# A change to a kernel

A Trainium2 kernel in raw Bass. Each change is traced through the code before it is run; then its result is given, and at the end why.

## The inputs

From the reference program:

~~~python
kernel_name = 'mk_sandwich_d1_jaxref_r8_a41854'
_drawn_inputs = setup_inputs
def setup_inputs(seed: int=0):
    np.random.seed(seed)
    _w = jnp.asarray
    def _L0_attn_setup():
        import jax, jax.numpy as jnp
        import numpy as np
        from jax import lax
        D_MODEL = 128
        STATE_DIM = 64
        BATCH = 4
        SEQ_LEN = 1024
        def _cayley_eigenvalues(a_params, n):
            half = n // 2
            a_full = jnp.zeros((n,), dtype=a_params.dtype)
            a_full = a_full.at[1:half + 1].set(a_params)
            a_full = a_full.at[half + 1:].set(-a_params[::-1][:n - half - 1])
            a_hat = jnp.fft.fft(a_full)
            omega = jnp.imag(a_hat)
            ones = jnp.ones_like(omega)
            num = lax.complex(ones, -omega)
            den = lax.complex(ones, omega)
            return num / den
        key = jax.random.key(seed)
        k1, k2, k3, k4 = jax.random.split(key, 4)
        u = jax.random.normal(k1, (BATCH, SEQ_LEN, D_MODEL), dtype=jnp.float32)
        a_params = jax.random.normal(k2, (STATE_DIM // 2,), dtype=jnp.float32) * 0.1
        B_w = jax.random.normal(k3, (STATE_DIM, D_MODEL), dtype=jnp.float32) / np.sqrt(D_MODEL)
        C_w = jax.random.normal(k4, (D_MODEL, STATE_DIM), dtype=jnp.float32) / np.sqrt(STATE_DIM)
        D = jnp.ones((D_MODEL,), dtype=jnp.float32)
        return {'u': u, 'a_params': a_params, 'B_w': B_w, 'C_w': C_w, 'D': D}
    _L0_attn_in = _L0_attn_setup()
    def _L0_ffn_setup():
        import jax, jax.numpy as jnp
        import numpy as np
        B, S, H = (2, 128, 128)
        E, F = (8, 512)
        GATE_TEMP = 0.1
        key = jax.random.key(seed)
        ks = jax.random.split(key, 6)
        s_h = 1.0 / np.sqrt(H)
        s_f = 1.0 / np.sqrt(F)
        return {'hidden_states': jax.random.normal(ks[0], (B, S, H), dtype=jnp.float32), 'w_router': jax.random.normal(ks[1], (H, E), dtype=jnp.float32) * s_h, 'w_gating': jax.random.normal(ks[2], (H, E), dtype=jnp.float32) * s_h, 'w_gate': jax.random.normal(ks[3], (E, H, F), dtype=jnp.float32) * s_h, 'w_up': jax.random.normal(ks[4], (E, H, F), dtype=jnp.float32) * s_h, 'w_down': jax.random.normal(ks[5], (E, F, H), dtype=jnp.float32) * s_f}
    _L0_ffn_in = _L0_ffn_setup()
    _d = {'L0_attn_u': _L0_attn_in['u'], 'L0_attn_a_params': _L0_attn_in['a_params'], 'L0_attn_B_w': _L0_attn_in['B_w'], 'L0_attn_C_w': _L0_attn_in['C_w'], 'L0_attn_D': _L0_attn_in['D'], 'L0_ffn_w_router': _L0_ffn_in['w_router'], 'L0_ffn_w_gating': _L0_ffn_in['w_gating'], 'L0_ffn_w_gate': _L0_ffn_in['w_gate'], 'L0_ffn_w_up': _L0_ffn_in['w_up'], 'L0_ffn_w_down': _L0_ffn_in['w_down']}
    _x0 = _d['L0_attn_u']
    _d['L0_attn_u'] = jax.random.normal(jax.random.fold_in(jax.random.key(seed), 1), (16, 512, 128), dtype=_x0.dtype)
    del _x0
    return _d
def setup_inputs(seed=0):
    import zlib
    import numpy as np
    out = dict(_drawn_inputs(seed))
    spreads = {'L0_attn_D': (1.0, 0.2)}
    factors = {}
    for name, (base, spread) in spreads.items():
        noise = np.random.default_rng([zlib.crc32(name.encode()), seed]).standard_normal(out[name].shape)
        drawn = base * np.exp(spread * noise) if base else spread * noise
        out[name] = jnp.asarray(drawn.astype(out[name].dtype))
    for name, factor in factors.items():
        out[name] = (out[name] * factor).astype(out[name].dtype)
    return out
~~~

## The kernel

This version passes the check below. Parts that the changes do not touch are left out, as marked.

~~~python
from contextlib import ExitStack
import numpy as np
import concourse.bass as bass
from concourse import mybir
P = 128
NCHUNK, SEQ, D = 16, 512, 128
NT = SEQ // P
NS = 64
E, F = 8, 512
NB = F // P
UNITS = E * NB
WCOLS = 3 * F
LAG = 3
RING = 4
GATE_SHARP = 10.0
AHEAD = 4
PIECES = WCOLS // F
TENSOR_AT = {"turn_cw": 4, "turn_x": 5, "bu": 9, "turn_out": 10, "c": 15, "turn_y": 16, "turn_xe": 26,
             "logits": 27}
SCALAR_AT = {"cw_t": 3, "hi_x": 8, "du": 8, "hi_w": 13, "fin_a": 14, "fin_b": 15, "z_a": 18, "z_b": 18,
             "hi_xe": 26, "silus": 28}
VECTOR_AT = {"weights": 1, "stats_x": 1, "var_x": 2, "norm_x": 3, "lo_x": 7, "enter": 8, "scan": 9,
             "fin_stats": 10, "fin_var": 10, "fin_shift": 11, "leave": 12, "lo_w": 13, "y": 15, "stats_y": 16, "var_y": 16,
             "shift": 18, "stats_x1": 22, "var_x1": 22, "norm_x1": 24, "lo_xe": 26, "softmax": 27, "exps": 30,
             "products": 31}
GPSIMD_AT = {"rstd_x": 2, "fin_rstd": 11, "fin_add": 14, "rstd_y": 16, "residual": 18, "rstd_x1": 22}
LN_EPS = 1e-5
MIX_EPS = 1e-9
HALF = SEQ // 2
WARM = (13, 3, 6, 18, 3)
SPLIT_BEFORE = (8, 10)
SMALL = 32
PROJ = P + D + 2 * E
POOL_LO = (1, 3)
def on_pool(k):
    return k % 4 in POOL_LO
N_POOL_LO = sum(on_pool(k) for k in range(UNITS))
N_DVE_LO = UNITS - N_POOL_LO
def lo_count(k):
    return sum(on_pool(j) == on_pool(k) for j in range(k + 1))
def build(nc, x_in, proj_in, a_in, sines_in, d_in, wgate_in, wup_in, wdown_in, out):
    f32, f32r = mybir.dt.float32, mybir.dt.float32r
    ALU, ACT, AX = mybir.AluOpType, mybir.ActivationFunctionType, mybir.AxisListType
    x_tok = x_in.rearrange("b (j p) d -> b p j d", p=P)
    out_tok = out.rearrange("b (j p) d -> b p j d", p=P)
    wdown_v = wdown_in.rearrange("e (b p) h -> e p b h", p=P)
    cw_dram = nc.dram_tensor("cw_scratch", [2, E * NT, P], f32, kind="Internal").ap()
    with ExitStack() as ctx:
        def sb(name, shape, dt=f32):
            return ctx.enter_context(nc.sbuf_tensor(name, shape, dt))
        def ps(name):
            return ctx.enter_context(nc.psum_tensor(name, [P, SEQ], f32))
        def sem(name):
            return ctx.enter_context(nc.semaphore(name))
        ident = sb("ident", [P, P])
        half = sb("half", [P, NT])
# ... lines 57 to 64 left out
        hid_hi, hid_lo = sb("hid_hi", [P, RING, SEQ], f32r), sb("hid_lo", [P, RING, SEQ], f32r)
        cw_b = sb("cw_b", [P, 4, SEQ])
        y_part = sb("y_part", [P, 2, SEQ])
        acc = sb("acc", [P, 2, SEQ])
        act_hi, act_lo = sb("act_hi", [P, SEQ], f32r), sb("act_lo", [P, SEQ], f32r)
        x_sb, xn = sb("x_sb", [P, NT, D]), sb("xn", [P, NT, D])
        y_sb = sb("y_sb", [P, SEQ])
        v_sb, sum_sb = sb("v_sb", [P, SEQ]), sb("sum_sb", [P, SEQ])
        z_sb = sb("z_sb", [P, NT, D])
        x1 = sb("x1", [P, 2, NT, D])
        o_sb = sb("o_sb", [P, NT, D])
        trig = sb("trig", [P, SEQ])
        proj_hi, proj_lo = sb("proj_hi", [P, P + D], f32r), sb("proj_lo", [P, P + D], f32r)
        router = sb("router", [P, 2, 2 * E], f32r)
        a_col, sines = sb("a_col", [NS // 2, 1]), sb("sines", [NS // 2, P])
        d_col = sb("d_col", [P, 1])
        ang = sb("ang", [P, 8])
        low = sb("low", [P, 2, SMALL + 1])
        high = sb("high", [P, 2, 4])
        stats, mv = sb("stats", [P, NT, 6]), sb("mv", [P, NT, 2])
        var_eps, rstd, shift = sb("var_eps", [P, NT]), sb("rstd", [P, NT]), sb("shift", [P, NT])
        lg, e_neg, e_pos = (sb(n, [P, NT, 2, E]) for n in ("lg", "e_neg", "e_pos"))
# ... lines 87 to 89 left out
        cw_t = sb("cw_t", [E * NT, P])
        stats2, mv2 = sb("stats2", [P, NT, 6]), sb("mv2", [P, NT, 2])
# ... lines 92 to 95 left out
        n_ps = ps("n_ps")
# ... lines 97 to 102 left out
        mix_link = sem("mix_link")
        soft_link = sem("soft_link")
        var_ready, rstd_ready = sem("var_ready"), sem("rstd_ready")
        xn_ready, xn_turned = sem("xn_ready"), sem("xn_turned")
        act_hi_ready, act_lo_ready, du_ready = sem("act_hi_ready"), sem("act_lo_ready"), sem("du_ready")
        bu_ready, w_ready, mixed_ready, y_ready = sem("bu_ready"), sem("w_ready"), sem("mixed_ready"), sem("y_ready")
        y_turned, shift_ready, z_ready, x1_ready = sem("y_turned"), sem("shift_ready"), sem("z_ready"), sem("x1_ready")
        xe_turned, xe_hi_ready, xe_lo_ready = sem("xe_turned"), sem("xe_hi_ready"), sem("xe_lo_ready")
        logits_ready, raw_read, lg_ready, silus_ready = sem("logits_ready"), sem("raw_read"), sem("lg_ready"), sem("silus_ready")
        cw_ready, cw_turned, cw_t_ready = sem("cw_ready"), sem("cw_turned"), sem("cw_t_ready")
        xn_tile, z_tile, x1_tile, fin_tile = sem("xn_tile"), sem("z_tile"), sem("x1_tile"), sem("fin_tile")
        w_half, act_hi_half, warmed = sem("w_half"), sem("act_hi_half"), sem("warmed")
        g_done, u_done, gate_ready, hid_ready = sem("g_done"), sem("u_done"), sem("gate_ready"), sem("hid_ready")
        hi_ready, lo_dve, lo_pool = sem("hi_ready"), sem("lo_dve"), sem("lo_pool")
        down_done, part_ready, part_added = sem("down_done"), sem("part_ready"), sem("part_added")
        fin_link, fin_turned, fin_var, fin_rstd = sem("fin_link"), sem("fin_turned"), sem("fin_var"), sem("fin_rstd")
        fin_shift, fin_z, fin_ready = sem("fin_shift"), sem("fin_z"), sem("fin_ready")
        MIX_LINKS, SOFT_LINKS, FIN_LINKS, ADDS = 11, 8, 3, E - 1
        def for_chunks(body):
            for c in range(NCHUNK):
                body(c, c % 2, c == 0, c == NCHUNK - 1)
        block = ctx.enter_context(nc.Block())
        @block.sync
        def _(sp):
            def load_x(c):
                sp.dma_start(x_sb[:], x_tok[c]).then_inc(x_loaded, 16)
            def load_expert(e):
                if e >= 2:
                    sp.wait_ge(w_lo_done, PIECES * (e - 1))
                s = e % 2
                sp.dma_start(stage[:, s, 0:F], wgate_in[e]).then_inc(w_loaded[s], 16)
                sp.dma_start(stage[:, s, F:2 * F], wup_in[e]).then_inc(w_loaded[s], 16)
                sp.dma_start(stage[:, s, 2 * F:].rearrange("p (b h) -> p b h", b=NB),
                             wdown_v[e]).then_inc(w_loaded[s], 16)
            def store_cw(c, par):
                sp.wait_ge(cw_t_ready, c + 1)
                sp.dma_start(cw_dram[par], cw_t[:]).then_inc(cw_stored, 16)
            def spread_cw(c, par, e, first):
                if e == 0:
                    sp.wait_ge(cw_stored, 16 * (c + 1))
                if not (first and e < 4):
                    sp.wait_ge(part_ready, E * c + e - 3)
                row = cw_dram[par, e * NT:(e + 1) * NT, :].rearrange("j p -> (j p)")
                row = row.rearrange("(a t) -> a t", a=1).broadcast_to([P, SEQ])
                sp.dma_start(cw_b[:, e % 4, :], row).then_inc(cw_spread[e % 4], 16)
            def store_out(c):
                sp.wait_ge(fin_ready, c + 1)
                sp.dma_start(out_tok[c], o_sb[:]).then_inc(out_free, 16)
            sp.dma_start(a_col[:], a_in).then_inc(angle_loaded, 16)
            sp.dma_start(sines[:], sines_in).then_inc(angle_loaded, 16)
            load_x(0)
            sp.dma_start(proj[:], proj_in).then_inc(small_loaded, 16)
            sp.dma_start(d_col[:], d_in).then_inc(small_loaded, 16)
            for e in range(AHEAD + 2):
                load_expert(e)
            def body(c, par, first, last):
                if not last:
                    sp.wait_ge(x1_ready, c + 1)
                    load_x(c + 1)
                store_cw(c, par)
                for e in range(E):
                    spread_cw(c, par, e, first)
                    if e == 4 and not first:
                        store_out(c - 1)
                    if first and e + AHEAD + 2 < E:
                        load_expert(e + AHEAD + 2)
            for_chunks(body)
            store_out(NCHUNK - 1)
            sp.wait_ge(out_free, 16 * (NCHUNK + 1))
            sp.wait_ge(cw_stored, 16 * NCHUNK)
        @block.tensor
        def _(pe):
            def exact(dst, w_h, w_l, x_h, x_l, start=True, stop=True):
                nc.tensor.matmul(dst, w_h, x_h, start=start, stop=False)
                nc.tensor.matmul(dst, w_h, x_l, start=False, stop=False)
                return nc.tensor.matmul(dst, w_l, x_h, start=False, stop=stop)
            def turn(dst, src):
                for j in range(NT):
                    last = nc.tensor.transpose(dst[:, j * P:(j + 1) * P], src(j), ident[:])
                return last
            def turn_tiles(n):
                for j in range(NT):
                    if j < NT - 1:
                        pe.wait_ge(xn_tile, (NT - 1) * n + j + 1)
                    else:
                        pe.wait_ge(xn_ready, n + 1)
                    last = nc.tensor.transpose(n_ps[:, j * P:(j + 1) * P], xn[:, j, :], ident[:])
                return last
            def keep_warm(n):
                for i in range(n):
                    last = nc.tensor.matmul(y_ps[1][:, 0:2 * P].rearrange("p (a b) -> p a b", a=2), ident[:],
                                            ident[:].unsqueeze(1).broadcast_to([P, 2, P]), start=True, stop=True)
                return last
            def mix_turn_x(c):
                pe.wait_ge(xn_ready, 2 * c + 1)
                pe.wait_ge(cw_t_ready, c)
                turn(n_ps, lambda j: xn[:, j, :]).then_inc(xn_turned, 1)
            def mix_bu(c, prologue=False):
                if prologue:
                    pe.wait_ge(trig_link, 1)
                else:
                    pe.wait_ge(raw_read, c)
                pe.wait_ge(act_hi_ready, 2 * c + 1)
                pe.wait_ge(act_lo_ready, 2 * c + 1)
                exact(m_ps[:], proj_hi[:, 0:P], proj_lo[:, 0:P], act_hi[:], act_lo[:]).then_inc(bu_ready, 1)
            def mix_c(c):
                pe.wait_ge(act_hi_ready, 2 * c + 2)
                pe.wait_ge(act_lo_ready, 2 * c + 2)
                exact(m_ps[:], proj_hi[:, P:P + D], proj_lo[:, P:P + D], act_hi[:], act_lo[:]).then_inc(mixed_ready, 1)
            def mix_turn_y(c, first):
                pe.wait_ge(y_ready, c + 1)
                if not first:
                    pe.wait_ge(fin_z, c - 1)
                turn(n_ps, lambda j: y_sb[:, j * P:(j + 1) * P]).then_inc(y_turned, 1)
            def mix_turn_xe(c):
                pe.wait_ge(xn_ready, 2 * c + 2)
                turn(n_ps, lambda j: xn[:, j, :]).then_inc(xe_turned, 1)
            def mix_logits(c, par):
                pe.wait_ge(xe_hi_ready, c + 1)
                pe.wait_ge(xe_lo_ready, c + 1)
                for j in range(NT):
                    t, at = slice(j * P, (j + 1) * P), 4 * E * j
                    nc.tensor.matmul(m_ps[:, at:at + 4 * E], xe_hi[:, par, t], router[:], start=True, stop=False)
                    last = nc.tensor.matmul(m_ps[:, at:at + 2 * E], xe_lo[:, par, t], router[:, 0, :], start=False, stop=True)
                last.then_inc(logits_ready, 1)
            def mix_turn_cw(c):
                pe.wait_ge(cw_ready, c + 1)
                nc.tensor.transpose(n_ps[:, 0:P], cw_pad[:], ident[:]).then_inc(cw_turned, 1)
            def turn_out(c, par, tail=False, last=False):
                pe.wait_ge(part_added, ADDS * (c + 1))
                if last:
                    pe.wait_ge(fin_z, c)
                elif tail:
                    pe.wait_ge(cw_t_ready, c + 2)
                else:
                    pe.wait_ge(act_lo_ready, 2 * c + 5)
                turn(n_ps, lambda j: acc[:, par, j * P:(j + 1) * P]).then_inc(fin_turned, 1)
            def gate_up(c, par, k, first):
                e, b, buf = k // NB, k % NB, k % 2
                if first and b == 0:
                    pe.wait_ge(w_lo_done, PIECES * (e + 1))
                for dst, off, used, done in ((g_ps[buf], 0, gate_ready, g_done), (u_ps[buf], F, hid_ready, u_done)):
                    if not (first and k < 2):
                        pe.wait_ge(used, UNITS * c + k - 1)
                    cols = slice(off + b * P, off + (b + 1) * P)
                    exact(dst[:], w_hi[:, e, cols], w_lo[:, e, cols], xe_hi[:, par, :],
                          xe_lo[:, par, :]).then_inc(done, 1)
            def down(c, k, first, last_unit=False):
                e, b = k // NB, k % NB
                pe.wait_ge(hi_ready, UNITS * c + k + 1)
                if last_unit:
                    pe.wait_ge(lo_dve, N_DVE_LO * NCHUNK + on_pool(k))
                elif on_pool(k):
                    pe.wait_ge(lo_pool, N_POOL_LO * c + lo_count(k))
                else:
                    pe.wait_ge(lo_dve, N_DVE_LO * c + lo_count(k))
                if b == 0 and first and e == 1:
                    pe.wait_ge(warmed, 1)
                if b == 0 and not (first and e < 2):
                    pe.wait_ge(part_ready, E * c + e - 1)
                cols = slice(2 * F + b * D, 2 * F + (b + 1) * D)
                last = exact(y_ps[e % 2][:], w_hi[:, e, cols], w_lo[:, e, cols],
                             hid_hi[:, k % RING, :], hid_lo[:, k % RING, :], start=b == 0, stop=b == NB - 1)
                last.then_inc(down_done, 1)
            pe.wait_ge(angle_loaded, 32)
            nc.tensor.matmul(m_ps[:, 0:1], sines[:], a_col[:], start=True, stop=True).then_inc(omega_ready, 1)
            pe.wait_ge(const_ready, 4)
            keep_warm(WARM[0])
# ... lines 271 to 282 left out
            def body(c, par, first, last):
                for k in range(UNITS):
# ... lines 285 to 293 left out
                    if not last:
# ... lines 295 to 297 left out
                            mix_bu(c + 1)
                        if k == TENSOR_AT["c"]:
                            mix_c(c + 1)
                        if k == TENSOR_AT["turn_y"]:
                            mix_turn_y(c + 1, first)
                        if k == TENSOR_AT["turn_xe"]:
                            mix_turn_xe(c + 1)
                        if k == TENSOR_AT["logits"]:
                            mix_logits(c + 1, 1 - par)
                    if k == TENSOR_AT["turn_out"] and not first:
                        turn_out(c - 1, 1 - par, tail=last)
            for_chunks(body)
            for k in range(UNITS - LAG, UNITS):
                down(NCHUNK - 1, k, False, last_unit=k == UNITS - 1)
            turn_out(NCHUNK - 1, (NCHUNK - 1) % 2, last=True)
        @block.scalar
        def _(act):
            def round_piece(e, i):
                if i == 0:
                    act.wait_ge(w_loaded[e % 2], 48 * (e // 2 + 1))
                cols = slice(i * F, (i + 1) * F)
                nc.scalar.activation(w_hi[:, e, cols], stage[:, e % 2, cols], ACT.Copy).then_inc(w_hi_done, 1)
            def mix_hi_x(c):
                act.wait_ge(xn_turned, c + 1)
                nc.scalar.activation(act_hi[:], n_ps[:], ACT.Copy).then_inc(act_hi_ready, 1)
            def mix_du(c):
                nc.scalar.activation(y_sb[:], n_ps[:], ACT.Copy, scale=d_col[:]).then_inc(du_ready, 1)
            def mix_hi_w(c):
                act.wait_ge(w_ready, c + 1)
                nc.scalar.activation(act_hi[:], v_sb[:], ACT.Copy).then_inc(act_hi_ready, 1)
            def mix_z(c, tiles):
                if tiles[0] == 0:
                    act.wait_ge(shift_ready, c + 1)
                for j in tiles:
                    last = nc.scalar.activation(z_sb[:, j, :], n_ps[:, j * P:(j + 1) * P], ACT.Identity,
                                                bias=shift[:, j:j + 1], scale=rstd[:, j:j + 1])
                if tiles[-1] == NT - 1:
                    last.then_inc(z_ready, 1)
            def mix_hi_xe(c, par):
                act.wait_ge(xe_turned, c + 1)
                nc.scalar.activation(xe_hi[:, par, :], n_ps[:], ACT.Copy).then_inc(xe_hi_ready, 1)
            def mix_silus(c):
                act.wait_ge(lg_ready, c + 1)
                nc.scalar.activation(e_neg[:], lg[:], ACT.Silu, bias=-1.0)
                nc.scalar.activation(e_pos[:], lg[:], ACT.Silu, bias=1.0, scale=-1.0).then_inc(silus_ready, 1)
            def mix_cw_t(c, first):
                act.wait_ge(cw_turned, c + 1)
                if not first:
                    act.wait_ge(cw_stored, 16 * c)
                nc.scalar.activation(cw_t[:], n_ps[0:E * NT, 0:P], ACT.Copy).then_inc(cw_t_ready, 1)
            def fin_scale(c, tiles):
                if tiles[0] == 0:
                    act.wait_ge(fin_shift, c + 1)
                    act.wait_ge(out_free, 16 * (c + 1))
                for j in tiles:
                    last = nc.scalar.activation(o_sb[:, j, :], n_ps[:, j * P:(j + 1) * P], ACT.Identity,
                                                bias=shift2[:, j:j + 1], scale=rstd2[:, j:j + 1])
                if tiles[-1] == NT - 1:
                    last.then_inc(fin_z, 1)
            def silu(c, k, first):
                act.wait_ge(g_done, UNITS * c + k + 1)
                if not (first and k < 2):
                    act.wait_ge(hid_ready, UNITS * c + k - 1)
                nc.scalar.activation(gate[:, k % 2, :], g_ps[k % 2][:], ACT.Silu).then_inc(gate_ready, 1)
            def hid_high(c, k, first):
                act.wait_ge(hid_ready, UNITS * c + k + 1)
                if not (first and k < RING):
                    act.wait_ge(down_done, UNITS * c + k + 1 - RING)
                nc.scalar.activation(hid_hi[:, k % RING, :], hid[:, k % RING, :], ACT.Copy).then_inc(hi_ready, 1)
# ... lines 367 to 382 left out
            for j in range(NT):
                nc.scalar.activation(z_sb[:, j, :], n_ps[:, j * P:(j + 1) * P], ACT.Identity, bias=shift[:, j:j + 1],
                                     scale=rstd[:, j:j + 1]).then_inc(z_tile if j < NT - 1 else z_ready, 1)
            mix_hi_xe(0, 0)
            def body(c, par, first, last):
# ... lines 388 to 420 left out
            hid_high(NCHUNK - 1, UNITS - 1, False)
            act.wait_ge(fin_shift, NCHUNK)
            act.wait_ge(out_free, 16 * NCHUNK)
            for j in range(NT):
                nc.scalar.activation(o_sb[:, j, :], n_ps[:, j * P:(j + 1) * P], ACT.Identity, bias=shift2[:, j:j + 1],
                                     scale=rstd2[:, j:j + 1]).then_inc(fin_tile if j < NT - 1 else fin_z, 1)
        @block.vector
        def _(dve):
            def measure(src, st, link):
                for j in range(NT):
                    last = nc.vector.bn_stats(st[:, j, :], src(j))
                last.then_inc(link, 1)
            def mean_var_1(st, m, ve, link, at):
                dve.wait_ge(link, at + 1)
                nc.vector.tensor_tensor(m[:], st[:, :, 1:3], st[:, :, 4:6], ALU.add)
                nc.vector.tensor_tensor(ve[:], st[:, :, 1], st[:, :, 4], ALU.subtract).then_inc(link, 1)
            def mean_var_2(m, ve, link, at):
                dve.wait_ge(link, at + 2)
                nc.vector.tensor_tensor(m[:], m[:], pair_mean[:], ALU.mult)
                nc.vector.scalar_tensor_tensor(out=ve[:], in0=ve[:], scalar=0.25, in1=ve[:], op0=ALU.mult,
                                               op1=ALU.mult).then_inc(link, 1)
            def mean_var_3(m, ve, link, at):
                dve.wait_ge(link, at + 3)
                return nc.vector.scalar_tensor_tensor(out=ve[:], in0=m[:, :, 1], scalar=LN_EPS, in1=ve[:],
                                                      op0=ALU.add, op1=ALU.add)
            def mean_var(st, m, ve, link, at):
                mean_var_1(st, m, ve, link, at)
                mean_var_2(m, ve, link, at)
                return mean_var_3(m, ve, link, at)
            def normalise(dst, src):
                for j in range(NT):
                    last = nc.vector.tensor_scalar(dst[:, j, :], src(j), mv[:, j, 0:1], rstd[:, j:j + 1],
                                                   ALU.subtract, ALU.mult)
                return last
            def shifts(dst, m, r):
                return nc.vector.scalar_tensor_tensor(out=dst[:], in0=m[:, :, 0], scalar=-1.0, in1=r[:],
                                                      op0=ALU.mult, op1=ALU.mult)
            def mix_stats_x(c):
                dve.wait_ge(x_loaded, 16 * (c + 1))
                measure(lambda j: x_sb[:, j, :], stats, mix_link)
            def mix_var(c, n):
                at = MIX_LINKS * c + (0, 5, 8)[n - 1]
                mean_var(stats, mv, var_eps, mix_link, at).then_inc(var_ready, 1)
            def mix_norm_x(c):
                dve.wait_ge(rstd_ready, 3 * c + 1)
                normalise(xn, lambda j: x_sb[:, j, :]).then_inc(xn_ready, 1)
            def mix_lo_x(c):
                dve.wait_ge(du_ready, c + 1)
                nc.vector.tensor_tensor(act_lo[:], n_ps[:], act_hi[:].bitcast(f32), ALU.subtract).then_inc(act_lo_ready, 1)
            def mix_enter(c):
                dve.wait_ge(bu_ready, c + 1)
                nc.vector.tensor_tensor(v_sb[:], m_ps[:], trig[:], ALU.mult).then_inc(mix_link, 1)
            def mix_scan(c):
                dve.wait_ge(mix_link, MIX_LINKS * c + 4)
                nc.vector.tensor_tensor_scan(sum_sb[:], v_sb[:], v_sb[:], 0.0, ALU.add, ALU.bypass).then_inc(mix_link, 1)
            def mix_leave(c):
                dve.wait_ge(mix_link, MIX_LINKS * c + 5)
                nc.vector.tensor_tensor(v_sb[:], sum_sb[:], trig[:], ALU.mult).then_inc(w_ready, 1)
            def mix_lo_w(c):
                dve.wait_ge(w_ready, c + 1)
                dve.wait_ge(act_hi_ready, 2 * c + 2)
                nc.vector.tensor_tensor(act_lo[:], v_sb[:], act_hi[:].bitcast(f32), ALU.subtract).then_inc(act_lo_ready, 1)
            def mix_y(c):
                dve.wait_ge(mixed_ready, c + 1)
                nc.vector.tensor_tensor(y_sb[:], m_ps[:], y_sb[:], ALU.add).then_inc(y_ready, 1)
            def mix_stats_y(c):
                dve.wait_ge(y_turned, c + 1)
                measure(lambda j: n_ps[:, j * P:(j + 1) * P], stats, mix_link)
            def mix_shift(c):
                dve.wait_ge(rstd_ready, 3 * c + 2)
                shifts(shift, mv, rstd).then_inc(shift_ready, 1)
            def mix_stats_x1(c, par):
                dve.wait_ge(x1_ready, c + 1)
                measure(lambda j: x1[:, par, j, :], stats, mix_link)
            def mix_norm_x1(c, par):
                dve.wait_ge(rstd_ready, 3 * c + 3)
                normalise(xn, lambda j: x1[:, par, j, :]).then_inc(xn_ready, 1)
            def mix_lo_xe(c, par):
                dve.wait_ge(xe_hi_ready, c + 1)
                nc.vector.tensor_tensor(xe_lo[:, par, :], n_ps[:], xe_hi[:, par, :].bitcast(f32), ALU.subtract).then_inc(xe_lo_ready, 1)
            def groups(t):
                return t[:].rearrange("p j r e -> p (j r) e")
            def wide(t, n):
                return t.unsqueeze(2).broadcast_to([P, t.shape[1], n])
            def mix_softmax_in(c):
                at = SOFT_LINKS * c
                pair = "p j r -> p (j r)"
                dve.wait_ge(logits_ready, c + 1)
                nc.vector.tensor_reduce(out=lg[:].rearrange("p j r e -> p j (r e)"),
                                        in_=m_ps[:, 0:NT * 4 * E].rearrange("p (j h q) -> p j q h", j=NT, h=2),
                                        op=ALU.add, axis=AX.X).then_inc(raw_read, 1)
                dve.wait_ge(raw_read, c + 1)
                nc.vector.tensor_reduce(out=gmax[:].rearrange(pair), in_=groups(lg), op=ALU.max,
# ... lines 514 to 519 left out
            def mix_exps(c):
                at = SOFT_LINKS * c + 2
                dve.wait_ge(silus_ready, c + 1)
                nc.vector.reciprocal(e_pos[:], e_pos[:]).then_inc(soft_link, 1)
                dve.wait_ge(soft_link, at + 1)
                nc.vector.scalar_tensor_tensor(out=groups(lg), in0=groups(e_neg), scalar=-1.0, in1=groups(e_pos),
                                               op0=ALU.mult, op1=ALU.mult).then_inc(soft_link, 1)
            def mix_products(c):
                at = SOFT_LINKS * c + 4
                dve.wait_ge(soft_link, at)
                nc.vector.tensor_tensor(pr[:], lg[:, :, 0, :], lg[:, :, 1, :], ALU.mult)
                nc.vector.tensor_reduce(out=gsum[:].rearrange("p j r -> p (j r)"), in_=groups(lg), op=ALU.add,
                                        axis=AX.X).then_inc(soft_link, 1)
                dve.wait_ge(soft_link, at + 1)
                nc.vector.tensor_reduce(out=psum_[:], in_=pr[:], op=ALU.add, axis=AX.X)
                nc.vector.tensor_tensor(den[:], gsum[:, :, 0], gsum[:, :, 1], ALU.mult).then_inc(soft_link, 1)
            def mix_weights(c):
                at = SOFT_LINKS * c + 6
                dve.wait_ge(soft_link, at)
                nc.vector.scalar_tensor_tensor(out=den[:], in0=den[:], scalar=MIX_EPS, in1=psum_[:],
                                               op0=ALU.mult, op1=ALU.add).then_inc(soft_link, 1)
                dve.wait_ge(soft_link, at + 1)
                nc.vector.reciprocal(den[:], den[:]).then_inc(soft_link, 1)
                dve.wait_ge(soft_link, at + 2)
                nc.vector.tensor_tensor(cw_pad[:, 0:E * NT].rearrange("p (e j) -> p j e", j=NT), pr[:],
                                        wide(den[:], E), ALU.mult).then_inc(cw_ready, 1)
            def fin_stats(c):
                dve.wait_ge(fin_turned, c + 1)
                measure(lambda j: n_ps[:, j * P:(j + 1) * P], stats2, fin_link)
            def fin_mean_var(c):
                mean_var(stats2, mv2, var_eps2, fin_link, FIN_LINKS * c).then_inc(fin_var, 1)
            def fin_shifts(c):
                dve.wait_ge(fin_rstd, c + 1)
                shifts(shift2, mv2, rstd2).then_inc(fin_shift, 1)
            def hidden(c, k, first):
                dve.wait_ge(gate_ready, UNITS * c + k + 1)
                dve.wait_ge(u_done, UNITS * c + k + 1)
                if not (first and k < RING):
                    cc, kk = (c, k - RING) if k >= RING else (c - 1, k - RING + UNITS)
                    if on_pool(kk):
                        dve.wait_ge(lo_pool, N_POOL_LO * cc + lo_count(kk))
                    else:
                        dve.wait_ge(lo_dve, N_DVE_LO * cc + lo_count(kk))
                nc.vector.tensor_tensor(hid[:, k % RING, :], gate[:, k % 2, :], u_ps[k % 2][:], ALU.mult).then_inc(hid_ready, 1)
            def hid_low(c, k, first, last_unit=False):
                if on_pool(k) and not last_unit:
                    return
                dve.wait_ge(hi_ready, UNITS * c + k + 1)
                nc.vector.tensor_tensor(hid_lo[:, k % RING, :], hid[:, k % RING, :], hid_hi[:, k % RING, :].bitcast(f32),
                                        ALU.subtract).then_inc(lo_dve, 1)
            def weigh(c, par, e, first):
                dve.wait_ge(down_done, UNITS * c + NB * (e + 1))
                dve.wait_ge(cw_spread[e % 4], 16 * (2 * c + e // 4 + 1))
                if e > 0 and not (first and e < 3):
                    dve.wait_ge(part_added, ADDS * c + max(e - 2, 0))
                dst = acc[:, par, :] if e == 0 else y_part[:, e % 2, :]
                nc.vector.tensor_tensor(dst, y_ps[e % 2][:], cw_b[:, e % 4, :], ALU.mult).then_inc(part_ready, 1)
            links = [0]
            def then(ins, *meanwhile):
                links[0] += 1
                ins.then_inc(trig_link, 1)
                for step in meanwhile:
                    step()
                dve.wait_ge(trig_link, links[0])
# ... lines 584 to 604 left out
            def unit(n, *meanwhile):
                co, si = low[:, 0, n:n + 1], low[:, 1, n:n + 1]
                then(nc.vector.tensor_tensor(norm, si, si, ALU.mult), *meanwhile[0:1])
                then(nc.vector.scalar_tensor_tensor(out=norm, in0=co, scalar=co, in1=norm, op0=ALU.mult,
                                                    op1=ALU.add), *meanwhile[1:2])
                then(nc.vector.tensor_scalar(norm, norm, -0.5, 1.5, ALU.mult, ALU.add), *meanwhile[2:3])
                then(nc.vector.tensor_scalar(low[:, :, n:n + 1], low[:, :, n:n + 1], norm, None, ALU.mult))
            unit(1, lambda: mean_var_1(stats, mv, var_eps, mix_link, 0), lambda: mean_var_2(mv, var_eps, mix_link, 0),
                 lambda: mean_var_3(mv, var_eps, mix_link, 0).then_inc(var_ready, 1))
            n = 1
            while n < SMALL:
# ... lines 616 to 632 left out
            while n < SEQ:
                old, new = slice(0, n), slice(n, 2 * n)
                if n == SEQ // 2:
                    then(nc.vector.tensor_scalar(v_cos[:, old], slope[:, old], si, None, ALU.mult))
                    nc.vector.scalar_tensor_tensor(out=trig[:, new], in0=trig[:, old], scalar=co, in1=v_cos[:, old],
                                                   op0=ALU.mult, op1=ALU.add).then_inc(trig_ready, 1)
                    break
                co2, si2 = high[:, 0, level:level + 1], high[:, 1, level:level + 1]
# ... lines 641 to 656 left out
            mix_scan(0)
            dve.wait_ge(mix_link, 5)
            nc.vector.tensor_tensor(v_sb[:, 0:HALF], sum_sb[:, 0:HALF], trig[:, 0:HALF], ALU.mult).then_inc(w_half, 1)
            nc.vector.tensor_tensor(v_sb[:, HALF:], sum_sb[:, HALF:], trig[:, HALF:], ALU.mult).then_inc(w_ready, 1)
# ... lines 661 to 665 left out
            nc.vector.tensor_tensor(act_lo[:, HALF:], v_sb[:, HALF:], act_hi[:, HALF:].bitcast(f32),
                                    ALU.subtract).then_inc(act_lo_ready, 1)
            mix_y(0)
            mix_stats_y(0)
            mix_var(0, 2)
            mix_shift(0)
            for j in range(NT + 1):
                if j < NT:
# ... lines 674 to 677 left out
                    nc.vector.tensor_tensor(x1[:, 0, j, :], x_sb[:, j, :], z_sb[:, j, :],
                                            ALU.add).then_inc(x1_tile if j < NT - 1 else x1_ready, 1)
                if j > 0:
                    if j < NT:
                        dve.wait_ge(x1_tile, j)
                    else:
                        dve.wait_ge(x1_ready, 1)
                    last = nc.vector.bn_stats(stats[:, j - 1, :], x1[:, 0, j - 1, :])
            last.then_inc(mix_link, 1)
            mix_var(0, 3)
            dve.wait_ge(rstd_ready, 3)
            for j in range(NT):
                nc.vector.tensor_scalar(xn[:, j, :], x1[:, 0, j, :], mv[:, j, 0:1], rstd[:, j:j + 1], ALU.subtract,
                                        ALU.mult).then_inc(xn_tile if j < NT - 1 else xn_ready, 1)
            mix_lo_xe(0, 0)
            def body(c, par, first, last):
                for k in range(UNITS):
# ... lines 695 to 710 left out
                    if not last:
# ... lines 712 to 741 left out
                        if k == VECTOR_AT["lo_xe"]:
                            mix_lo_xe(c + 1, 1 - par)
                        if k == VECTOR_AT["softmax"]:
                            mix_softmax_in(c + 1)
                        if k == VECTOR_AT["exps"]:
                            mix_exps(c + 1)
                        if k == VECTOR_AT["products"]:
                            mix_products(c + 1)
                    if not first:
                        if k == VECTOR_AT["fin_stats"]:
                            fin_stats(c - 1)
                        if k == VECTOR_AT["fin_var"]:
                            fin_mean_var(c - 1)
                        if k == VECTOR_AT["fin_shift"]:
                            fin_shifts(c - 1)
            for_chunks(body)
            hid_low(NCHUNK - 1, UNITS - 1, False, last_unit=True)
            weigh(NCHUNK - 1, (NCHUNK - 1) % 2, E - 2, False)
            weigh(NCHUNK - 1, (NCHUNK - 1) % 2, E - 1, False)
            dve.wait_ge(part_ready, E * NCHUNK)
            dve.wait_ge(part_added, ADDS * NCHUNK - 1)
            end = (NCHUNK - 1) % 2
            nc.vector.tensor_tensor(acc[:, end, :], acc[:, end, :], y_part[:, (E - 1) % 2, :],
                                    ALU.add).then_inc(part_added, 1)
            fin_stats(NCHUNK - 1)
            fin_mean_var(NCHUNK - 1)
            fin_shifts(NCHUNK - 1)
            for j in range(NT):
                if j < NT - 1:
                    dve.wait_ge(fin_tile, j + 1)
                else:
                    dve.wait_ge(fin_z, NCHUNK)
                last = nc.vector.tensor_tensor(o_sb[:, j, :], x1[:, end, j, :], o_sb[:, j, :], ALU.add)
            last.then_inc(fin_ready, 1)
        @block.gpsimd
        def _(pool):
            def split_piece(e, i):
                pool.wait_ge(w_hi_done, PIECES * e + i + 1)
                cols = slice(i * F, (i + 1) * F)
                nc.gpsimd.tensor_tensor(w_lo[:, e, cols], stage[:, e % 2, cols], w_hi[:, e, cols].bitcast(f32),
                                        ALU.subtract).then_inc(w_lo_done, 1)
            def mix_rstd(c, n):
                pool.wait_ge(var_ready, 3 * c + n)
                nc.gpsimd.tensor_tensor(rstd[:], var_eps[:], half[:], ALU.pow).then_inc(rstd_ready, 1)
            def mix_residual(c, par):
                pool.wait_ge(z_ready, c + 1)
                nc.gpsimd.tensor_tensor(x1[:, par], x_sb[:], z_sb[:], ALU.add).then_inc(x1_ready, 1)
            def fin_rsqrt(c):
                pool.wait_ge(fin_var, c + 1)
                nc.gpsimd.tensor_tensor(rstd2[:], var_eps2[:], half[:], ALU.pow).then_inc(fin_rstd, 1)
            def fin_residual(c, par):
                pool.wait_ge(fin_z, c + 1)
                nc.gpsimd.tensor_tensor(o_sb[:], x1[:, par], o_sb[:], ALU.add).then_inc(fin_ready, 1)
            def hid_low(c, k, first):
                if not on_pool(k):
                    return
                pool.wait_ge(hi_ready, UNITS * c + k + 1)
                nc.gpsimd.tensor_tensor(hid_lo[:, k % RING, :], hid[:, k % RING, :], hid_hi[:, k % RING, :].bitcast(f32),
                                        ALU.subtract).then_inc(lo_pool, 1)
            def add_part(c, par, e):
                pool.wait_ge(part_ready, E * c + e + 1)
                if e > 1:
                    pool.wait_ge(part_added, ADDS * c + e - 1)
                nc.gpsimd.tensor_tensor(acc[:, par, :], acc[:, par, :], y_part[:, e % 2, :], ALU.add).then_inc(part_added, 1)
            nc.gpsimd.memset(ident[:], 0.0).then_inc(const_ready, 1)
            pool.wait_ge(const_ready, 2)
            nc.gpsimd.affine_select(out=ident[:], in_=ident[:], compare_op=ALU.not_equal, fill=1.0, base=0,
# ... lines 809 to 811 left out
            for j in range(NT):
                nc.gpsimd.tensor_scalar(xn[:, j, :], x_sb[:, j, :], mv[:, j, 0:1], rstd[:, j:j + 1], ALU.subtract,
                                        ALU.mult).then_inc(xn_tile if j < NT - 1 else xn_ready, 1)
            pool.wait_ge(proj_split, 1)
            nc.gpsimd.tensor_tensor(router[:, 1, :], proj[:, P + D:], router[:, 0, :].bitcast(f32), ALU.subtract)
# ... lines 817 to 854 left out
def sine_rows():
    m = np.arange(NS)
    source = np.where(m <= NS // 2, m - 1, NS - m)
    sign = np.where(m <= NS // 2, 1.0, -1.0) * (m > 0)
    wave = -np.sin(2.0 * np.pi * ((m[:, None] * m[None, :]) % NS) / NS)
    rows = np.zeros((NS // 2, NS))
    for i in range(1, NS):
        rows[source[i]] += sign[i] * wave[i]
    return np.concatenate([rows, rows], axis=1).astype(np.float32)
def kernel(L0_attn_u, L0_attn_a_params, L0_attn_B_w, L0_attn_C_w, L0_attn_D, L0_ffn_w_router, L0_ffn_w_gating,
# ... lines 865 to 880 left out
    args = [nc.dram_tensor(n, a.shape, mybir.dt.from_np(a.dtype), kind="ExternalInput").ap() for n, a in arrays.items()]
    args.append(nc.dram_tensor("x_out", (NCHUNK, SEQ, D), mybir.dt.float32, kind="ExternalOutput").ap())
# ... lines 883 to 885 left out
~~~

## The check

Each version is built for the chip and then run in the instruction-level simulator with its race detector on. The run must end, and the outputs must be finite and agree with the reference within bounds. A version can fail by a data race, a semaphore race, a deadlock, NaN or inf, wrong values, a read of memory that it has not written, or a refusal by the build. The simulator fills memory that was never written with NaN and refuses most reads of bytes that still belong to an earlier tile.

## Change 1, to the kernel above

~~~diff
--- before.py
+++ after.py
@@ -15,15 +15,15 @@
 GATE_SHARP = 10.0
 AHEAD = 4
 PIECES = WCOLS // F
-TENSOR_AT = {"turn_cw": 4, "turn_x": 5, "bu": 9, "turn_out": 10, "c": 15, "turn_y": 16, "turn_xe": 26,
+TENSOR_AT = {"turn_cw": 4, "turn_x": 5, "bu": 9, "c": 15, "turn_y": 16, "turn_xe": 26,
              "logits": 27}
-SCALAR_AT = {"cw_t": 3, "hi_x": 8, "du": 8, "hi_w": 13, "fin_a": 14, "fin_b": 15, "z_a": 18, "z_b": 18,
+SCALAR_AT = {"cw_t": 3, "hi_x": 8, "du": 8, "hi_w": 13, "fin_a": 19, "fin_b": 20, "z_a": 18, "z_b": 18,
              "hi_xe": 26, "silus": 28}
 VECTOR_AT = {"weights": 1, "stats_x": 1, "var_x": 2, "norm_x": 3, "lo_x": 7, "enter": 8, "scan": 9,
-             "fin_stats": 10, "fin_var": 10, "fin_shift": 11, "leave": 12, "lo_w": 13, "y": 15, "stats_y": 16, "var_y": 16,
+             "fin_turn": 6, "fin_stats": 14, "fin_var": 14, "fin_shift": 15, "leave": 12, "lo_w": 13, "y": 15, "stats_y": 16, "var_y": 16,
              "shift": 18, "stats_x1": 22, "var_x1": 22, "norm_x1": 24, "lo_xe": 26, "softmax": 27, "exps": 30,
              "products": 31}
-GPSIMD_AT = {"rstd_x": 2, "fin_rstd": 11, "fin_add": 14, "rstd_y": 16, "residual": 18, "rstd_x1": 22}
+GPSIMD_AT = {"rstd_x": 2, "fin_rstd": 15, "fin_add": 21, "rstd_y": 16, "residual": 18, "rstd_x1": 22}
 LN_EPS = 1e-5
 MIX_EPS = 1e-9
 HALF = SEQ // 2
@@ -31,6 +31,7 @@
 SPLIT_BEFORE = (8, 10)
 SMALL = 32
 PROJ = P + D + 2 * E
+FIN_STORED = 16 * (D // SMALL)
 POOL_LO = (1, 3)
 def on_pool(k):
     return k % 4 in POOL_LO
@@ -44,6 +45,7 @@
     x_tok = x_in.rearrange("b (j p) d -> b p j d", p=P)
     out_tok = out.rearrange("b (j p) d -> b p j d", p=P)
     wdown_v = wdown_in.rearrange("e (b p) h -> e p b h", p=P)
+    out_dram = nc.dram_tensor("out_scratch", [SEQ, D], f32, kind="Internal").ap()
     cw_dram = nc.dram_tensor("cw_scratch", [2, E * NT, P], f32, kind="Internal").ap()
     with ExitStack() as ctx:
         def sb(name, shape, dt=f32):
@@ -73,6 +75,7 @@
         z_sb = sb("z_sb", [P, NT, D])
         x1 = sb("x1", [P, 2, NT, D])
         o_sb = sb("o_sb", [P, NT, D])
+        acc_t, ffn = sb("acc_t", [P, SEQ]), sb("ffn", [P, NT, D])
         trig = sb("trig", [P, SEQ])
         proj_hi, proj_lo = sb("proj_hi", [P, P + D], f32r), sb("proj_lo", [P, P + D], f32r)
         router = sb("router", [P, 2, 2 * E], f32r)
@@ -116,6 +119,7 @@
         hi_ready, lo_dve, lo_pool = sem("hi_ready"), sem("lo_dve"), sem("lo_pool")
         down_done, part_ready, part_added = sem("down_done"), sem("part_ready"), sem("part_added")
         fin_link, fin_turned, fin_var, fin_rstd = sem("fin_link"), sem("fin_turned"), sem("fin_var"), sem("fin_rstd")
+        fin_stored, fin_loaded = sem("fin_stored"), sem("fin_loaded")
         fin_shift, fin_z, fin_ready = sem("fin_shift"), sem("fin_z"), sem("fin_ready")
         MIX_LINKS, SOFT_LINKS, FIN_LINKS, ADDS = 11, 8, 3, E - 1
         def for_chunks(body):
@@ -145,6 +149,19 @@
                 row = cw_dram[par, e * NT:(e + 1) * NT, :].rearrange("j p -> (j p)")
                 row = row.rearrange("(a t) -> a t", a=1).broadcast_to([P, SEQ])
                 sp.dma_start(cw_b[:, e % 4, :], row).then_inc(cw_spread[e % 4], 16)
+            def turn_blocks(c):
+                sp.wait_ge(fin_turned, c + 1)
+                if c > 0:
+                    sp.wait_ge(fin_loaded, 16 * c)
+                blocks = out_dram.rearrange("(b c) (a r) -> a c b r", c=SMALL, r=SMALL)
+                for a in range(D // SMALL):
+                    sp.dma_start(blocks[a], acc_t[a * SMALL:(a + 1) * SMALL, :].rearrange("c (b r) -> c b r", r=SMALL)
+                                 ).then_inc(fin_stored, 16)
+            def load_blocks(c):
+                sp.wait_ge(fin_stored, FIN_STORED * (c + 1))
+                if c > 0:
+                    sp.wait_ge(fin_z, c)
+                sp.dma_start(ffn[:], out_dram.rearrange("(j p) d -> p j d", p=P)).then_inc(fin_loaded, 16)
             def store_out(c):
                 sp.wait_ge(fin_ready, c + 1)
                 sp.dma_start(out_tok[c], o_sb[:]).then_inc(out_free, 16)
@@ -162,7 +179,10 @@
                 store_cw(c, par)
                 for e in range(E):
                     spread_cw(c, par, e, first)
-                    if e == 4 and not first:
+                    if e == 3 and not first:
+                        turn_blocks(c - 1)
+                        load_blocks(c - 1)
+                    if e == E - 1 and not first:
                         store_out(c - 1)
                     if first and e + AHEAD + 2 < E:
                         load_expert(e + AHEAD + 2)
@@ -211,8 +231,6 @@
                 exact(m_ps[:], proj_hi[:, P:P + D], proj_lo[:, P:P + D], act_hi[:], act_lo[:]).then_inc(mixed_ready, 1)
             def mix_turn_y(c, first):
                 pe.wait_ge(y_ready, c + 1)
-                if not first:
-                    pe.wait_ge(fin_z, c - 1)
                 turn(n_ps, lambda j: y_sb[:, j * P:(j + 1) * P]).then_inc(y_turned, 1)
             def mix_turn_xe(c):
                 pe.wait_ge(xn_ready, 2 * c + 2)
@@ -228,14 +246,9 @@
             def mix_turn_cw(c):
                 pe.wait_ge(cw_ready, c + 1)
                 nc.tensor.transpose(n_ps[:, 0:P], cw_pad[:], ident[:]).then_inc(cw_turned, 1)
-            def turn_out(c, par, tail=False, last=False):
+            def turn_out_last(c, par):
                 pe.wait_ge(part_added, ADDS * (c + 1))
-                if last:
-                    pe.wait_ge(fin_z, c)
-                elif tail:
-                    pe.wait_ge(cw_t_ready, c + 2)
-                else:
-                    pe.wait_ge(act_lo_ready, 2 * c + 5)
+                pe.wait_ge(cw_t_ready, c + 1)
                 turn(n_ps, lambda j: acc[:, par, j * P:(j + 1) * P]).then_inc(fin_turned, 1)
             def gate_up(c, par, k, first):
                 e, b, buf = k // NB, k % NB, k % 2
@@ -304,12 +317,10 @@
                             mix_turn_xe(c + 1)
                         if k == TENSOR_AT["logits"]:
                             mix_logits(c + 1, 1 - par)
-                    if k == TENSOR_AT["turn_out"] and not first:
-                        turn_out(c - 1, 1 - par, tail=last)
             for_chunks(body)
             for k in range(UNITS - LAG, UNITS):
                 down(NCHUNK - 1, k, False, last_unit=k == UNITS - 1)
-            turn_out(NCHUNK - 1, (NCHUNK - 1) % 2, last=True)
+            turn_out_last(NCHUNK - 1, (NCHUNK - 1) % 2)
         @block.scalar
         def _(act):
             def round_piece(e, i):
@@ -350,7 +361,7 @@
                     act.wait_ge(fin_shift, c + 1)
                     act.wait_ge(out_free, 16 * (c + 1))
                 for j in tiles:
-                    last = nc.scalar.activation(o_sb[:, j, :], n_ps[:, j * P:(j + 1) * P], ACT.Identity,
+                    last = nc.scalar.activation(o_sb[:, j, :], ffn[:, j, :], ACT.Identity,
                                                 bias=shift2[:, j:j + 1], scale=rstd2[:, j:j + 1])
                 if tiles[-1] == NT - 1:
                     last.then_inc(fin_z, 1)
@@ -543,7 +554,15 @@
                 dve.wait_ge(soft_link, at + 2)
                 nc.vector.tensor_tensor(cw_pad[:, 0:E * NT].rearrange("p (e j) -> p j e", j=NT), pr[:],
                                         wide(den[:], E), ALU.mult).then_inc(cw_ready, 1)
+            def fin_turn(c, par):
+                dve.wait_ge(part_added, ADDS * (c + 1))
+                if c > 0:
+                    dve.wait_ge(fin_stored, FIN_STORED * c)
+                nc.vector.transpose(acc_t[:], acc[:, par, :]).then_inc(fin_turned, 1)
             def fin_stats(c):
+                dve.wait_ge(fin_loaded, 16 * (c + 1))
+                measure(lambda j: ffn[:, j, :], stats2, fin_link)
+            def fin_stats_last(c):
                 dve.wait_ge(fin_turned, c + 1)
                 measure(lambda j: n_ps[:, j * P:(j + 1) * P], stats2, fin_link)
             def fin_mean_var(c):
@@ -748,6 +767,8 @@
                         if k == VECTOR_AT["products"]:
                             mix_products(c + 1)
                     if not first:
+                        if k == VECTOR_AT["fin_turn"]:
+                            fin_turn(c - 1, 1 - par)
                         if k == VECTOR_AT["fin_stats"]:
                             fin_stats(c - 1)
                         if k == VECTOR_AT["fin_var"]:
@@ -763,7 +784,7 @@
             end = (NCHUNK - 1) % 2
             nc.vector.tensor_tensor(acc[:, end, :], acc[:, end, :], y_part[:, (E - 1) % 2, :],
                                     ALU.add).then_inc(part_added, 1)
-            fin_stats(NCHUNK - 1)
+            fin_stats_last(NCHUNK - 1)
             fin_mean_var(NCHUNK - 1)
             fin_shifts(NCHUNK - 1)
             for j in range(NT):
~~~

### Trace

1. The diff, in order.
   - Schedule tables: PE loses `turn_out`. ACT `fin_a`/`fin_b` move from 14/15 to 19/20. DVE gains `fin_turn` at 6, and `fin_stats`, `fin_var`, `fin_shift` move to 14, 14, 15. Pool `fin_rstd` moves from 11 to 15 and `fin_add` from 14 to 21.
   - `FIN_STORED` = 16 * 4 = 64.
   - New DRAM `out_scratch` [512,128], SBUF `acc_t` and `ffn`, semaphores `fin_stored` and `fin_loaded`.
   - SP: `turn_blocks` and `load_blocks` at e == 3; `store_out` moves from e == 4 to e == 7.
   - PE: `mix_turn_y` loses the `fin_z` wait; `turn_out` becomes `turn_out_last`.
   - ACT: `fin_scale` reads `ffn` instead of `n_ps`.
   - DVE: `fin_turn` is new, `fin_stats` reads `ffn`, `fin_stats_last` reads `n_ps`.

2. Does the block transpose land each element correctly? The Trainium skill's VectorE page says DVE transposes 32×32 blocks independently, so acc_t[32a+c, 32b+r] = acc[32a+r, 32b+c]. The store view "(b c) (a r) -> a c b r" puts this at out_dram[32b+c, 32a+r], that is token 32b+c, feature 32a+r. The load gives ffn[p, j, d] = acc[d, 128j+p], the layout the PE transpose gave. The four stores have 32 partitions each and disjoint columns. The indices hold.

3. Are the scratch buffers ordered? For c = 0, `fin_turn` increments `fin_turned` to 1, SP stores, `fin_stored` reaches 64, and the load follows. For c = 7, `fin_turn` waits `fin_stored` >= 448 before overwriting `acc_t`; `turn_blocks` waits `fin_loaded` >= 112 before overwriting DRAM; `load_blocks` waits `fin_stored` >= 512 and `fin_z` >= 7, so `fin_scale(6)` has read `ffn`. For c = 14 the counts are 896, 224, 960 and 14. Only complete totals are waited for, and each batch is issued after the previous total. Closed.

4. Does `fin_turned`, now incremented by two engines, race? DVE makes 15 increments (c = 0..14). PE adds the sixteenth after `part_added` >= 112, whose last increment is the DVE add after all chunks. SP's waits end at 15. The order is forced.

5. Removed PE waits and `n_ps`. `mix_turn_y` waits `y_ready`, which is behind `mix_lo_x` on DVE, itself behind `du_ready`; both readers of the previous `n_ps` contents are finished. `turn_out_last` waits `cw_t_ready` >= 16, the last ACT read of `n_ps` in chunk 15. `rstd2` and `shift2` for chunk 15 follow `fin_scale(14)` through hid_high, down, weigh and `part_added`. Closed.

6. Deadlock at the new places. `fin_turn` at k = 6 needs `weigh(c-1, 7)` and Pool's last add. The DVE tail holds weigh 6 and 7, so weigh 7 falls early in the next chunk; its exact k, and Pool's `add_part` slot, are in lines left out. `fin_shift` at 15 against `fin_rstd` at 15 repeats the old 11/11 pair, shifted by four units. SP at e == 3 waits only for DVE k = 6 and older events. `store_out(c-1)` after spread 7 waits for Pool k = 21, and `fin_scale(c-1)` needs `store_out(c-2)`. No cycle appears in the printed lines.

7. The moved Pool read: what does `fin_add` at 21 find in `x1`? `mix_residual` does `nc.gpsimd.tensor_tensor(x1[:, par], x_sb[:], z_sb[:], ALU.add)` at k = 18. `fin_residual` does `nc.gpsimd.tensor_tensor(o_sb[:], x1[:, par], o_sb[:], ALU.add)`. During body(c), the mixer works on chunk c+1 with parity 1 - par (as in `mix_logits(c + 1, 1 - par)`), and the finish works on chunk c-1, whose parity is also 1 - par (as in `fin_turn(c - 1, 1 - par)`). The Pool body is left out, but chunk parity fixes both buffers.

8. Run by hand. Body 1: at k = 18 Pool writes x1[:, 0] for chunk 2; at k = 21 it reads x1[:, 0] for the output of chunk 0. Chunk 0's residual has been overwritten. Body 8: k = 18 writes x1[:, 1] for chunk 9; k = 21 wants chunk 7. Body 14: chunk 15 overwrites chunk 13. Body 15 has no mixer, so chunk 14 survives, and the tail's chunk 15 reads its own. Before the change `fin_add` at 14 preceded `residual` at 18, which kept the two-slot buffer sufficient. Fourteen of sixteen chunks now add a different chunk's residual.

9. Is the new write-then-read ordered by a semaphore? The write increments `x1_ready`. Its printed waiters are DVE `stats_x1` at k = 22 and SP's `load_x` in the next body, and `fin_add` is behind neither. `fin_add` waits only `fin_z`, from ACT at k = 20, whose chain (`fin_shift`, `out_free`, `ffn`) does not contain this `x1_ready`. Pool's intermediate `hid_low` and `add_part` waits concern hidden units and parts.

10. Is same-engine order enough? The Trainium skill's GPSIMD page says completion of a Pool instruction does not hold back the next one, and that dependence across cores needs a wait; here each core reads its own partitions, so silicon staleness is not shown by that rule. The kernel itself nevertheless waits for Pool's own results before rereading them: `part_added` in `add_part`, `const_ready` before `affine_select`. DVE waits on its own `mix_link`, `soft_link` and `part_ready` the same way. The new `x1` read lacks any such wait, so it is an unordered write/read pair for a detector that does not accept same-queue order.

11. Weighing. The transpose path and its semaphores hold. The `x1` reuse is a certain fault: the wrong chunk is read on every in-order schedule. The same pair also lacks a semaphore, so the race detector would meet it in body 1, before any output is compared. The forecast is a data race on `x1` between `mix_residual` and `fin_residual`; if same-queue order is accepted, the failure is wrong values in chunks 0 to 13.

Verdict before the run: it fails with a data race (chance of passing: 4 in 100).

### Result

The version failed with a data race.

~~~text
RaceCondition: Single-core race (core 0)
READ(x1) without proper synchronization with prior op WRITE(x1) which is Pool instruction #82, but this READ is only synchronized with Pool instructions through #80.
Prior Instruction I-16609 :  PL TensorTensor wait:S[z_ready]>=3 out=[dt.float32@x1_set:[[1024, 128], [1, 512]]] in=[dt.float32@x_sb_set:[[512, 128], [1, 512]], dt.float32@z_sb_set:[[512, 128], [1, 512]]] op=AluOpType.add  update:S[x1_ready]++1
Current Instruction I-16616 :  PL TensorTensor wait:S[fin_z]>=1 out=[dt.float32@o_sb_set:[[512, 128], [1, 512]]] in=[dt.float32@x1_set:[[1024, 128], [1, 512]], dt.float32@o_sb_set:[[512, 128], [1, 512]]] op=AluOpType.add  update:S[fin_ready]++1
~~~

## Trying a fix

Steps 8 and 9 found this. `z_ready`>=3 marks `mix_residual(2)`, Pool #82; `fin_z`>=1 marks `fin_residual(0)`, synchronised only through #80. The finish must precede k = 18, and the residual must wait for that finish. A third `x1` slot would touch unprinted parity calls.

~~~diff
--- before.py
+++ after.py
@@ -18,5 +18,5 @@
 TENSOR_AT = {"turn_cw": 4, "turn_x": 5, "bu": 9, "c": 15, "turn_y": 16, "turn_xe": 26,
              "logits": 27}
-SCALAR_AT = {"cw_t": 3, "hi_x": 8, "du": 8, "hi_w": 13, "fin_a": 19, "fin_b": 20, "z_a": 18, "z_b": 18,
+SCALAR_AT = {"cw_t": 3, "hi_x": 8, "du": 8, "hi_w": 13, "fin_a": 17, "fin_b": 17, "z_a": 18, "z_b": 18,
              "hi_xe": 26, "silus": 28}
 VECTOR_AT = {"weights": 1, "stats_x": 1, "var_x": 2, "norm_x": 3, "lo_x": 7, "enter": 8, "scan": 9,
@@ -24,5 +24,5 @@
              "shift": 18, "stats_x1": 22, "var_x1": 22, "norm_x1": 24, "lo_xe": 26, "softmax": 27, "exps": 30,
              "products": 31}
-GPSIMD_AT = {"rstd_x": 2, "fin_rstd": 15, "fin_add": 21, "rstd_y": 16, "residual": 18, "rstd_x1": 22}
+GPSIMD_AT = {"rstd_x": 2, "fin_rstd": 15, "fin_add": 17, "rstd_y": 16, "residual": 18, "rstd_x1": 22}
 LN_EPS = 1e-5
 MIX_EPS = 1e-9
@@ -807,4 +807,6 @@
             def mix_residual(c, par):
                 pool.wait_ge(z_ready, c + 1)
+                if c > 1:
+                    pool.wait_ge(fin_ready, c - 1)
                 nc.gpsimd.tensor_tensor(x1[:, par], x_sb[:], z_sb[:], ALU.add).then_inc(x1_ready, 1)
             def fin_rsqrt(c):
~~~

At k = 17 Pool now reads chunk c-1 before k = 18 writes chunk c+1 into that slot, and `fin_ready` >= c proves the read complete. The scale moves to ACT k = 17, two units after `fin_rstd`, the spacing that `rstd_y` and `z_a` have. The risks are a deadlock through an unprinted slot order, since two tables meet at 17, and a second race in the transpose path that the first one hid. Both look unlikely. Chance of passing: 80 in 100.

The patched version passed the check.

The run confirms that the unprinted loops order the finish before the refill and that nothing deadlocks; the patched version was not run on a chip. It cures the fault and gives up the later slots 19, 20 and 21 of the change. "A third `x1` slot would touch unprinted parity calls" is false: the printed helpers that index `x1` already receive `c`, so moving the finish is one choice. The added `fin_ready` wait was not tested alone; the kernel before the change passed without it, with the finish at 14, so the runs leave open whether a finish at 17 needs it.

## Why change 1 failed

The message gives the deciding rule: a Pool read needs synchronization with an earlier Pool write to the same bytes. `pool.wait_ge(fin_z, c + 1)` does not cover the residual's `x1_ready` increment. Before the change, `"fin_add": 14` read the slot before `"residual": 18` refilled it, and that placement protected the kernel.

A chip would be harmed, by the code: with the queue in order, chunks 0 to 13 receive the residual of the chunk two later. Not run on a chip. A semaphore wait between the refill and the late read would have ordered the pair and left the wrong data.

The trace in hindsight. Steps 7 to 9 decided it, and they hold. Rechecked: 64 per chunk gives 448, 512, 896 and 960; `ADDS` * 16 = 112; bodies 1 to 14 spoil fourteen chunks, 0 to 13.

The message settles the open doubt of step 10: the detector does not take Pool queue order as synchronization for this pair. It also confirms body 1 as the first place and the order inferred in steps 7 and 8, which rested on the left-out Pool body.

Step 6 leaned on left-out loop lines. The patched version keeps the transpose path and the DVE slots and ran to the end in the simulator, but it does not test the ACT slots 19 and 20 or the Pool slot 21. The wrong values named in step 11 are absent from it, because each finish reads its slot before the refill.

To carry over. When a schedule change moves the last read of a rotating buffer later or its refill earlier, recount how many chunks are live between write and last read against the number of slots, and check that the read and the refill are ordered in the intended direction even on the same Pool queue.
